# A change to a kernel

A Trainium2 kernel in raw Bass. Each change is traced through the code before it is run; then its result is given, and at the end why.

## The inputs

From the reference program:

~~~python
kernel_name = 'mk_gnn_resnorm_d4_gnn_r32_f1d2d3'
~~~

The reference program's inputs, by name, type and shape:

~~~text
x: float32 [3125, 64]
src: int32 [100000]
dst: int32 [100000]
edge_type_32: int32 [100000]
L0_gnn_W1a: float32 [64, 128]
L0_gnn_b1a: float32 [128]
L0_gnn_W1b: float32 [128, 128]
L0_gnn_b1b: float32 [128]
L0_gnn_W2a: float32 [128, 128]
L0_gnn_b2a: float32 [128]
L0_gnn_W2b: float32 [128, 64]
L0_gnn_b2b: float32 [64]
L1_gnn_relation_emb: float32 [32, 64]
L1_gnn_W: float32 [128, 64]
L2_gnn_W: float32 [64, 64]
L2_gnn_att_src: float32 [64]
L2_gnn_att_dst: float32 [64]
L2_gnn_bias: float32 [64]
L2_gnn_W_ih: float32 [192, 64]
L2_gnn_W_hh: float32 [192, 64]
L2_gnn_b_ih: float32 [192]
L2_gnn_b_hh: float32 [192]
L3_gnn_W0: float32 [3, 64, 128]
L3_gnn_b0: float32 [128]
L3_gnn_W1: float32 [3, 128, 128]
L3_gnn_b1: float32 [128]
L3_gnn_W2: float32 [3, 128, 128]
L3_gnn_b2: float32 [128]
L3_gnn_W3: float32 [3, 128, 64]
L3_gnn_b3: float32 [64]
L3_gnn_ln_g: float32 [3, 128]
L3_gnn_ln_b: float32 [3, 128]
~~~

## The kernel

This version passes the check below. Parts that the changes do not touch are left out, as marked.

~~~python
import numpy as np
from contextlib import ExitStack
import concourse.bass as bass
from concourse import mybir
F32, F16, BF16 = mybir.dt.float32, mybir.dt.float16, mybir.dt.bfloat16
I32 = mybir.dt.int32
ALU = mybir.AluOpType
ACT = mybir.ActivationFunctionType
AXX = mybir.AxisListType.X
P = 128
N, D, E, NREL = 3125, 64, 100000, 32
NB = -(-N // P)
NPAD = NB * P
NT = -(-E // P)
TG = 4
NG = -(-NT // TG)
TP = NG * TG
RB = -(-NT // P)
LAST = E - (NT - 1) * P
# ... lines 20 to 25 stand in the diff
BSTEPS = NG + NB - 1
LO = 2048.0
BIG = 1.0e30
EPS = 1e-5
SLOPE = 0.2
HELD = 6
# ... lines 32 to 35 left out
CW = 4
CHUNKS = -(-NB // CW)
PEN = 5
G3W = 3 * D
class Signal:
    def __init__(self, sem, step):
        self.sem, self.step, self.base = sem, step, 0
    def at(self, i=0):
        return self.base + (i + 1) * self.step
    def close(self, n):
        self.base += n * self.step
class Order:
    def __init__(self, eng, sem):
        self.eng, self.sem, self.n = eng, sem, 0
# ... lines 50 to 55 left out
class Kit:
    def __init__(self, nc, ctx):
        self.nc, self.ctx = nc, ctx
        self.pe, self.dve, self.act, self.pool, self.sp = nc.tensor, nc.vector, nc.scalar, nc.gpsimd, nc.sync
        self.known = {}
        self.V = Order(self.dve, ctx.enter_context(nc.semaphore("vector_order")))
        self.A = Order(self.act, ctx.enter_context(nc.semaphore("scalar_order")))
        self.G = Order(self.pool, ctx.enter_context(nc.semaphore("gpsimd_order")))
        self.stages = [(e, Order(e, ctx.enter_context(nc.semaphore(n + "_stage"))))
                       for e, n in ((self.pe, "tensor"), (self.dve, "vector"), (self.act, "scalar"), (self.pool, "gpsimd"))]
    def sig(self, name, step=1):
        if name not in self.known:
            self.known[name] = Signal(self.ctx.enter_context(self.nc.semaphore(name)), step)
        return self.known[name]
    def meet(self, names):
        engines = [{"pe": self.pe, "dve": self.dve, "act": self.act, "pool": self.pool, "sp": self.sp}[n] for n in names.split()]
        ends = [(o.sem, o.mark(e.drain())) for e, o in self.stages if e in engines]
        for e in engines:
            for sem, n in ends:
                e.wait_ge(sem, n)
class Names:
    pass
def carver(arena, start=0):
    at = [start]
    def carve(name, shape, dt):
        size = int(np.prod(shape[1:])) * mybir.dt.size(dt) // 2
        size += size % 2
        flat = arena[0:shape[0], at[0]:at[0] + size]
        at[0] += size
        flat = flat if dt == F16 else flat.bitcast(dt)
        axes = "abcd"[:len(shape) - 1]
        if len(shape) == 2:
            return flat
        return flat.rearrange(f"p ({' '.join(axes)}) -> p {' '.join(axes)}", **dict(zip(axes, shape[1:])))
    carve.at = lambda: at[0]
    return carve
def load_row(k, eng, row, least, most):
    return k.nc.values_load_multi_w_load_instructions(
        row, engines=[eng.engine], min_val=least, max_val=most,
        skip_runtime_bounds_check_because="the walk's steps stay in range by how they are counted")[1]
def constants(k, sb, first, cst):
    iota_i = first("iota_i", [P, 512], I32)
    pcol_i = first("pcol_i", [P, 1], I32)
    cst.iota = sb("iota", [P, 256], F32)
    cst.pcol = sb("pcol", [P, 1], F32)
    cst.iota16 = sb("iota16", [P, NB * WIN], F16)
    cst.ident = sb("ident", [P, P], F32)
    cst.ident16 = sb("ident16", [P, P], F16)
    cst.ones = sb("ones", [P, P], F32)
    iota_made = k.sig("iota_made")
    def on_pool(pool):
        pool.iota(iota_i[:, :], pattern=[[1, 512]], base=0, channel_multiplier=0)
        pool.iota(pcol_i[:, :], pattern=[[0, 1]], base=0, channel_multiplier=1).then_inc(iota_made.sem, 1)
    def on_dve(dve):
        dve.wait_ge(iota_made.sem, 1)
# ... lines 111 to 118 left out
    k.meet("pe dve act pool sp")
def rank_edges(k, sb, cst, psum, dram, arena, S):
    names = (("src", NPAD), ("dst", NPAD), ("edge_type_32", 0))
# ... lines 122 to 150 stand in the diff
        for m, (name, _) in enumerate(names):
            r = raw[name]
            sp.wait_ge(pad_set.sem, pad_set.at(m))
# ... lines 154 to 166 stand in the diff
            dve.wait_ge(edges_in.sem, edges_in.at(8))
            if m:
                dve.wait_ge(cols_turned.sem, cols_turned.at(m * RB - 1))
            dve.tensor_copy(rows_f[:, :, :], raw[name][:, :, :]).then_inc(cols_cast.sem, 1)
            if m == 0:
                dve.wait_ge(cols_copied.sem, cols_copied.at(RB - 1))
                V(dve.tensor_copy(col_i[:, 0, :], src_f[:, :]))
                V(dve.tensor_scalar(col_i[:, 1, :], col_i[:, 0, :], 7, None, ALU.logical_shift_right))
                dve.tensor_copy(src_a[:, :], col_i[:, 1, :])
                V(dve.tensor_copy(src_a16[:, :], col_i[:, 1, :]))
# ... lines 177 to 183 stand in the diff
                dve.wait_ge(tile_counts.sem, tile_counts.at(it))
                if it:
                    dve.wait_ge(scanned.sem, scanned.at(it - 1))
                dve.tensor_tensor_scan(flat[:, c:c + n], psum[it % 3][:, 0:n], zero[:, 0:n],
                                       flat[:, c - 1:c] if it else 0.0, ALU.add, ALU.add).then_inc(scanned.sem, 1)
            if 1 <= it <= len(wide):
                c, n = wide[it - 1]
                dve.wait_ge(scanned.sem, scanned.at(it - 1))
                dve.tensor_tensor(mine[:, it % 3, 0:n], flat[:, c:c + n], psum[3 + (it - 1) % 3][:, 0:n], ALU.add).then_inc(added.sem, 1)
# ... lines 193 to 210 stand in the diff
        V(dve.tensor_scalar(col_i[:, 1, :], col_i[:, 0, :], WIN - 1, None, ALU.bitwise_and))
# ... lines 212 to 218 stand in the diff
            for blk in range(RB):
                j = m * RB + blk
                if j >= 2:
                    pe.wait_ge(cols_copied.sem, cols_copied.at(j - 2))
                pe.transpose(psum[6 + j % 2][:, 0:P], rows_f[:, blk, :], cst.ident[:, :]).then_inc(cols_turned.sem, 1)
        for i, (c, n) in enumerate(wide):
            pe.wait_ge(one_made.sem, one_made.at((c + n - 1) // TP))
            if i >= 3:
                pe.wait_ge(scanned.sem, scanned.at(i - 3))
                pe.wait_ge(added.sem, added.at(i - 3))
            pe.matmul(psum[i % 3][:, 0:n], ones16[:, :], flat_hot[:, c:c + n], start=True, stop=True)
            pe.matmul(psum[3 + i % 3][:, 0:n], later[:, :], flat_hot[:, c:c + n], start=True, stop=True).then_inc(tile_counts.sem, 1)
    def on_act(act):
        for m in range(3):
            for blk in range(RB):
                j = m * RB + blk
# ... lines 235 to 250 stand in the diff
    on_act(k.act)
# ... lines 252 to 267 stand in the diff
    V = k.V
    def on_dve(dve):
        dve.tensor_tensor(c_row[0:1, 1:ng], first[0:1, tg:TP:tg], cst.iota16[0:1, 1:ng], ALU.add)
        dve.memset(c_row[0:1, 0:1], 0.0).then_inc(row_made.sem, 1)
        for blk in range(blocks):
# ... lines 273 to 275 left out
        for blk in range(blocks):
            V(dve.tensor_scalar(le[:, :], c_all[:, :], step[:, blk:blk + 1], None, ALU.is_le))
            V(dve.tensor_reduce(count[:, blk:blk + 1], le[:, :], axis=AXX, op=ALU.add))
        dve.drain().then_inc(counted.sem, 1)
        dve.wait_ge(turned.sem, turned.at())
        dve.tensor_scalar(count_t[:, :], psum[0][0:blocks, 0:P], -1.0, None, ALU.add).then_inc(copied.sem, 1)
        dve.wait_ge(moved.sem, moved.at(blocks - 1))
        for blk in range(blocks):
            ins = dve.tensor_tensor(j_row[0:1, blk * P:(blk + 1) * P], cst.iota[0:1, 0:P], g_row[0:1, blk * P:(blk + 1) * P], ALU.subtract)
# ... lines 285 to 291 stand in the diff
        pe.wait_ge(counted.sem, counted.at())
        pe.transpose(psum[0][0:blocks, 0:P], count[:, :], cst.ident[:, :]).then_inc(turned.sem, 1)
    def on_sp(sp):
        sp.wait_ge(copied.sem, copied.at())
        for blk in range(blocks):
            sp.dma_start(g_row[0:1, blk * P:(blk + 1) * P], count_t[blk:blk + 1, :]).then_inc(moved.sem, 16)
# ... lines 298 to 304 left out
def load_nodes(k, x, src, arena):
    padded, nodes_in = k.sig("nodes_padded"), k.sig("nodes_in", 16)
    cut = NB * NPAD * 5 // 8
    def on_dve(dve):
        dve.memset(x[:, NB - 1, :], 0.0).then_inc(padded.sem, 1)
        dve.wait_ge(nodes_in.sem, nodes_in.at(1))
        dve.memset(arena[:, 0:cut], 0.0)
    def on_sp(sp):
        sp.wait_ge(padded.sem, padded.at())
        sp.dma_start(x[:, 0:NB - 1, :], src[0:(NB - 1) * P].rearrange("(a b) d -> b a d", b=P)).then_inc(nodes_in.sem, 16)
        sp.dma_start(x[0:N - (NB - 1) * P, NB - 1, :], src[(NB - 1) * P:N]).then_inc(nodes_in.sem, 16)
    def on_act(act):
        act.wait_ge(nodes_in.sem, nodes_in.at(1))
        act.memzero(arena[:, cut:])
    on_dve(k.dve)
    on_sp(k.sp)
# ... lines 321 to 392 stand in the diff
        ins = pe.matmul(bank[:, 0:w], A[:, a, J * P:(J + 1) * P], parts[:, a, :], start=(a == 0),
                        stop=(a == NB - 1 and itself is None))
    if itself is not None:
        ins = pe.matmul(bank[:, 0:w], itself, parts[:, J, :], start=False, stop=True)
# ... lines 397 to 399 left out
    V = k.V
# ... lines 401 to 410 left out
def layer_norm(k, x, out, work, stat, f, eps=EPS):
    dve, act, V = k.dve, k.act, k.V
    nb = x.shape[1]
    mean, var = stat[:, 0, 0:nb], stat[:, 1, 0:nb]
    wide = lambda s: s.unsqueeze(2).to_broadcast([P, nb, f])
    centred, squared, ready = k.sig("norm_centred"), k.sig("norm_squared"), k.sig("root_in")
    V(dve.tensor_reduce(mean, x, axis=AXX, op=ALU.add))
# ... lines 418 to 422 left out
    V(dve.tensor_reduce(var, work, axis=AXX, op=ALU.add))
# ... lines 424 to 429 left out
    for it in range(n + max(lags)):
# ... lines 431 to 499 left out
def layer_gin(k, sb, cst, psum, dram, A, x):
    w1a, w1b = sb("w1a", [D, P], F32), sb("w1b", [P, P], F32)
    w2a, w2b = sb("w2a", [P, P], F32), sb("w2b", [P, D], F32)
    bias = sb("gin_bias", [P, 2], F32)
# ... lines 504 to 562 left out
    for s in (high, rest_made, lows):
        s.close(NB)
    k.meet("dve act pe sp")
# ... lines 566 to 592 stand in the diff
    own = carve("own_scores", [P, NB, NREL], F32)
    ht = carve("ht", [D, 2, P], F32)
    filled, turned, copied = k.sig("table_filled"), k.sig("nodes_turned"), k.sig("nodes_copied")
    made, evac, out = k.sig("nodes_made"), k.sig("table_evac"), k.sig("table_out", 16)
    parted, lessened = k.sig("table_parted"), k.sig("table_lessened")
    def on_pe(pe):
        for stage, i in lagged(NB, (0, 1)):
            if stage == 0:
                if i >= 2:
                    pe.wait_ge(copied.sem, copied.at(i - 2))
                pe.transpose(psum[i % 2][0:D, 0:P], h_in[:, i, :], cst.ident[:, :]).then_inc(turned.sem, 1)
            else:
                pe.wait_ge(copied.sem, copied.at(i))
                if i >= 4:
                    pe.wait_ge(filled.sem, filled.at(i - 4))
                pe.matmul(psum[2 + i % 4][:, 0:2 * NREL], ht[:, i % 2, :], scores_w, start=True, stop=True).then_inc(made.sem, 1)
# ... lines 609 to 635 left out
        sp.dma_start(dram["table"].rearrange("(a b) c -> b a c", b=P), rows).then_inc(out.sem, 16)
# ... lines 637 to 658 left out
    pairs, lane = carve("lane_pairs", [P, 2, 2, P], F32), carve("lane", [P, 2, P], F32)
    now, fade = carve("largest_now", [P, 4], F32), carve("fade", [P, 4], F32)
    tiles = [min(TG, NT - g * TG) for g in range(NG)]
    tails = [k.sig(f"tails{r}", 16) for r in range(8)]
    step_cols, hot_made, turned, own_made = k.sig("step_columns"), k.sig("own_hot"), k.sig("own_turned"), k.sig("own_copied")
# ... lines 664 to 666 left out
    kept, gaps, weighed, summed, added, counts = k.sig("most_kept"), k.sig("sum_gap"), k.sig("sum_weights"), k.sig("block_summed"), k.sig("block_added"), k.sig("degree_added")
    landed = lambda g: tails[g % 8].at(sum(tiles[g % 8:g + 1:8]) - 1)
    row = lambda t, at: t[:, bass.ds(at, 1), :].rearrange("p o c -> p (o c)")
    scores, lookups, lanes, rows, sums = psum[0:2], psum[2:4], psum[4], psum[5], psum[6:8]
    def on_pool(pool):
        for g in range(NG):
            if g >= 8:
                pool.wait_ge(tails[g % 8].sem, landed(g - 8))
            if g >= RG:
                pool.wait_ge(summed.sem, summed.at(g - RG + NB - 1))
            for t in range(tiles[g]):
                j = g * TG + t
                pool.indirect_dma_start(ring[:, j % (RG * TG), :], None, dram["table"],
                                        bass.IndirectOffsetOnAxis(ap=S.dst_i[:, j:j + 1], axis=0)).then_inc(tails[g % 8].sem, 16)
    def on_pe(pe):
        at_j, at_r = {}, {}
# ... lines 683 to 726 left out
        at_g, at_j, at_h = {}, {}, {}
# ... lines 728 to 769 left out
        at_j, at_a = {}, {}
# ... lines 771 to 864 left out
def attention_hop(k, arena, start, cst, psum, dram, S, scores_w, x, ent, h_in, hop):
# ... lines 866 to 868 left out
    at = carve.at()
# ... lines 870 to 874 left out
    dve, V = k.dve, k.V
    part, square = acc[:, :, 0:D], carver(arena, rest)("squares", [P, NB, D], F32)
# ... lines 877 to 895 left out
def layer_attention(k, cst, psum, dram, arena, x, S, keep):
    dve, pe, act, sp = k.dve, k.pe, k.act, k.sp
    region = (HELD * NPAD)
    spilled, restored = k.sig("adjacency_spilled", 16), k.sig("adjacency_restored", 16)
# ... lines 900 to 907 stand in the diff
    S.step_typ = keep("step_typ", [P, BSTEPS, TG], BF16)
    S.step_count = keep("step_count", [P, BSTEPS], F32)
    scores_w = keep("scores_w", [D, 2 * NREL], F32)
    first = carver(arena, region)
# ... lines 912 to 914 left out
    cst.minus_block = keep("minus_block", [P, NB], F32)
    cst.iota_st = keep("iota_st", [P, P, TG], BF16)
    cst.iota_rel = keep("iota_rel", [P, TG, NREL], BF16)
    cst.ident_b = keep("ident_b", [P, P], BF16)
    relation_in, turned, copied, made = k.sig("weights_in", 16), k.sig("nodes_turned"), k.sig("nodes_copied"), k.sig("nodes_made")
# ... lines 920 to 942 left out
        V = k.V
# ... lines 944 to 963 left out
    room = lambda st: (lambda name, shape, dt: st.enter_context(k.nc.sbuf_tensor(name, shape, dt)))
# ... lines 965 to 971 left out
def gat_attention(k, sb, cst, psum, dram, A, x, gat):
# ... lines 973 to 976 left out
    far = sb("gat_far", [P, 1], F32)
    restored = k.sig("adjacency_restored", 16)
    V = k.V
# ... lines 980 to 983 left out
        turned, copied, made, kept = k.sig("nodes_turned"), k.sig("nodes_copied"), k.sig("nodes_made"), k.sig("gat_kept")
# ... lines 985 to 1025 left out
    with ExitStack() as st:
        pen = st.enter_context(k.nc.sbuf_tensor("gat_penalty", [P, PEN, CW * P], F32))
        low = st.enter_context(k.nc.sbuf_tensor("gat_low", [P, 2, CW * P], F32))
# ... lines 1029 to 1072 left out
    rows = sb("gat_rows", [P, 2, 2, CW * P], F32)
# ... lines 1074 to 1079 left out
    steps = [(c, a) for c in range(CHUNKS) for a in range(NB)]
# ... lines 1081 to 1163 left out
    bias = sb("gat_bias", [P, D], F32)
# ... lines 1165 to 1171 left out
    V = k.V
# ... lines 1173 to 1175 left out
    turned, copied, made = k.sig("nodes_turned"), k.sig("nodes_copied"), k.sig("nodes_made")
# ... lines 1177 to 1243 left out
        part = gate[:, :, 0:D]
# ... lines 1245 to 1260 left out
    dve, pe, act, sp, V = k.dve, k.pe, k.act, k.sp, k.V
# ... lines 1262 to 1268 left out
    whole = [carver(r)("whole", [P, NB, P], F32) for r in part_room]
    cst.dinv = [root[:, i, :] for i in range(5)]
# ... lines 1271 to 1298 left out
    wide = w_now[:, :, 0:D]
# ... lines 1300 to 1313 left out
    ins = None
# ... lines 1315 to 1324 left out
    V = k.V
    w_in, gain_in, w_made = k.sig("weights_in", 16), k.sig("cheb_gain_in", 16), k.sig("cheb_w_made")
    summed, taken, h_turned, turned = k.sig("block_gathered"), k.sig("cheb_taken"), k.sig("nodes_turned"), k.sig("cheb_turned")
    copied, scaled_made, high, rest, low = k.sig("nodes_copied"), k.sig("cheb_scaled"), k.sig("split_high"), k.sig("split_rest"), k.sig("split_low")
# ... lines 1329 to 1342 left out
    wide = lambda c, n, m=P: c.unsqueeze(2).to_broadcast([P, n, m])
# ... lines 1344 to 1554 left out
    def on_pool(pool):
        def shift(q):
            layer, hop, c = turns[q]
            f, n = CHEB_CHUNKS[c]
            v, i = y[:, f:f + n, :], half(layer, c)
            if c == 0:
                pool.wait_ge(gain_in.sem, gain_in.at(2 * layer + 1))
            pool.wait_ge(normed.sem, normed.at(i))
            k.G(pool.tensor_tensor(v, v, along(gain[:, 0, :], n), ALU.mult))
            pool.tensor_tensor(v, v, along(gain[:, 1, :], n), ALU.add).then_inc(shifted.sem, 1)
        def scale(q):
            layer, hop, c = turns[q]
            f, n = CHEB_CHUNKS[c]
            i, work = half(layer, c), work_of(c, n)
            if layer < LAYERS - 1:
                pool.wait_ge(y_made.sem, y_made.at(i))
                pool.tensor_tensor(work, y[:, f:f + n, :], wide(cst.dinv[0][:, f:f + n], n), ALU.mult).then_inc(y_scaled.sem, 1)
                pool.wait_ge(y_high.sem, y_high.at(i))
                pool.tensor_tensor(work, work, broad[0][:, f:f + n, 0:P], ALU.subtract).then_inc(y_rest.sem, 1)
        for q, (layer, hop, c) in enumerate(turns):
            if hop:
                if c:
                    scale(q - 1)
                shift(q)
                if c == NC - 1:
                    scale(q)
# ... lines 1581 to 1595 left out
def cheb_last(k, rings, cst, psum, A, y, parts, w_now, b_all):
# ... lines 1597 to 1602 left out
    V = k.V
    weights, w_made = k.sig("weights_in", 16), k.sig("cheb_w_made")
    turned, copied, made, outs = k.sig("nodes_turned"), k.sig("nodes_copied"), k.sig("nodes_made"), k.sig("block_out")
# ... lines 1606 to 1681 left out
    def on_dve(dve):
        for q, (hop, c) in enumerate(turns):
            f, n = CHEB_CHUNKS[c]
            wide = lambda m: cst.dinv[m][:, f:f + n].unsqueeze(2).to_broadcast([P, n, D])
            both = psum[2][:, 0:n * P].rearrange("p (n c) -> p n c", n=n)
            now = t[:, 0:n, :]
# ... lines 1688 to 1718 left out
def store(k, x, out):
    done = k.sig("result_out", 16)
    k.sp.dma_start(out[0:(NB - 1) * P].rearrange("(a b) d -> b a d", b=P), x[:, 0:NB - 1, :]).then_inc(done.sem, 16)
    k.sp.dma_start(out[(NB - 1) * P:N], x[0:N - (NB - 1) * P, NB - 1, :]).then_inc(done.sem, 16)
    k.sp.wait_ge(done.sem, done.at(1))
def build(nc, dram, out):
    with ExitStack() as ctx:
        k = Kit(nc, ctx)
        cst, S = Names(), Names()
        def room(stack):
            return lambda name, shape, dt: stack.enter_context(nc.sbuf_tensor(name, shape, dt))
        sb = room(ctx)
        psum = [ctx.enter_context(nc.psum_tensor(f"bank{i}", [P, 512], F32)) for i in range(8)]
        arena = sb("adjacency", [P, NB * NPAD], F16)
        A = arena[:, :].rearrange("b (a n) -> b a n", a=NB)
        x_room = sb("x_nodes", [P, NB * D * 2], F16)
        x = carver(x_room)("x", [P, NB, D], F32)
        cst.stat = sb("stat", [P, 4, NB], F32)
        S.degree = sb("degree", [P, NB], F32)
# ... lines 1738 to 1757 stand in the diff
                layer_gin(k, room(st), cst, psum, dram, A, x)
        with ExitStack() as st:
# ... lines 1760 to 1765 left out
        store(k, x, out)
def scratch(nc, dram):
# ... lines 1768 to 1774 stand in the diff
          "L2_gnn_W", "L2_gnn_att_src", "L2_gnn_att_dst", "L2_gnn_bias", "L2_gnn_W_ih", "L2_gnn_W_hh", "L2_gnn_b_ih",
          "L2_gnn_b_hh",
# ... lines 1777 to 1784 left out
    arrays, dram = {}, {}
# ... lines 1786 to 1788 left out
        dram[name] = nc.dram_tensor("in_" + name, a.shape, _mybir.dt.from_np(a.dtype), kind="ExternalInput").ap()
# ... lines 1790 to 1794 left out
~~~

## The check

Each version is built for the chip and then run in the instruction-level simulator with its race detector on. The run must end, and the outputs must be finite and agree with the reference within bounds. A version can fail by a data race, a semaphore race, a deadlock, NaN or inf, wrong values, a read of memory that it has not written, or a refusal by the build. The simulator fills memory that was never written with NaN and refuses most reads of bytes that still belong to an earlier tile.

## Change 1, to the kernel above

~~~diff
--- before.py
+++ after.py
@@ -20,6 +20,8 @@
 WIN = 16
 NWIN = NPAD // WIN
 TGA = 2
+SLOTS = 5
+MAGIC = 12582912.0
 AHEAD = 8
 NGA = -(-NT // TGA)
 ASTEPS = NGA + NWIN - 1
@@ -122,29 +124,30 @@
     first = carver(arena)
     raw = {name: first("raw_" + name, [P, RB, P], I32) for name, _ in names}
     rows_f = first("rows_f", [P, RB, P], F32)
-    pad_pair = first("pad_pair", [P, 2], I32)
     col_i = first("col_i", [P, 2, TP], I32)
     cols = [first(f"col_{m}", [P, TP], F32) for m in range(3)]
     src_f, dst_f, typ_f = cols
     src_a = first("src_a", [P, TP], F32)
+    src_b = first("src_b", [P, TP], F32)
     src_a16 = first("src_a16", [P, TP], F16)
     ones16 = first("ones16", [P, P], F16)
     later = first("later", [P, P], F16)
     one_a = first("one_a", [P, NB, TP], F16)
-    counted = first("counted", [P, NB, TP], F32)
+    counted = first("counted", [P, 4 + NB * TP], F32)
     mine = sb("mine", [P, 3, 512], F32)
-    zero = sb("zeros", [P, 512], F32)
-    pos_f = sb("pos_f", [P, TP], F32)
-    pos_i, lo_i, hi_i = [sb(n, [P, TP], I32) for n in ("pos_i", "lo_i", "hi_i")]
+    starts = sb("group_starts", [P, NB * NG], F16)
+    whole = sb("start_tile", [P, 2, 512 // TG], F32)
+    zero = first("zeros", [P, 512], F32)
+    over_raw = carver(arena)
+    pos_f, place_f, tile_f = [over_raw(n, [P, TP], F32) for n in ("pos_f", "place_f", "tile_f")]
     flat_hot = one_a.rearrange("p a k -> p (a k)")
-    flat = counted.rearrange("p a k -> p (a k)")
+    flat = counted[:, 4:4 + NB * TP]
     wide = [(c, min(512, NB * TP - c)) for c in range(0, NB * TP, 512)]
-    quarter = TP // 4
     pad_set, edges_in = k.sig("pad_set"), k.sig("edges_in", 16)
-    pads_made, pads_out = k.sig("pads_made"), k.sig("pads_out", 16)
     cols_cast, cols_turned, cols_copied = k.sig("cols_cast"), k.sig("edges_turned"), k.sig("edges_copied")
-    one_made, tile_counts, scanned, added, placed = k.sig("one_made"), k.sig("tile_counts"), k.sig("scanned"), k.sig("mine_added"), k.sig("placed")
-    S.scattered = k.sig("sorted_out", 16)
+    one_made, tile_counts, scanned, added = k.sig("one_made"), k.sig("tile_counts"), k.sig("scanned"), k.sig("mine_added")
+    cleared, kept = k.sig("count_cleared"), k.sig("starts_kept")
+    starts_out, starts_in = k.sig("starts_out", 16), k.sig("starts_in", 16)
     def on_sp(sp):
         full = (RB - 1) * P
         rest = NT - 1 - full
@@ -154,13 +157,20 @@
             sp.dma_start(r[:, 0:RB - 1, :], dram[name][0:full * P].rearrange("(b q c) -> q b c", q=P, c=P)).then_inc(edges_in.sem, 16)
             sp.dma_start(r[0:rest, RB - 1, :], dram[name][full * P:(NT - 1) * P].rearrange("(q c) -> q c", c=P)).then_inc(edges_in.sem, 16)
             sp.dma_start(r[rest:rest + 1, RB - 1, 0:LAST], dram[name][(NT - 1) * P:E].rearrange("(q c) -> q c", q=1)).then_inc(edges_in.sem, 16)
-        sp.wait_ge(pads_made.sem, pads_made.at())
-        sp.dma_start(dram["sorted"].rearrange("(q k) c -> q k c", q=P)[LAST:P, NT - 1, :], pad_pair[LAST:P, :]).then_inc(pads_out.sem, 16)
+        sp.wait_ge(kept.sem, kept.at(len(wide) - 1))
+        sp.dma_start(dram["starts"].rearrange("(o a) g -> o (a g)", o=1), starts[0:1, :]).then_inc(starts_out.sem, 16)
+        sp.wait_ge(starts_out.sem, starts_out.at())
+        for slot in range(SLOTS):
+            sp.dma_start(S.tile_raw[slot:NB * SLOTS:SLOTS, :], dram["starts"]).then_inc(starts_in.sem, 16)
+    def floor_of_fifth(dve, out, x):
+        V = k.V
+        V(dve.tensor_scalar(out, x, 1.0 / SLOTS, -0.4, ALU.mult, ALU.add))
+        V(dve.tensor_scalar(out, out, MAGIC, None, ALU.add))
+        V(dve.tensor_scalar(out, out, -MAGIC, None, ALU.add))
     def on_dve(dve):
         V = k.V
-        dve.memset(pad_pair[:, 0:1], NPAD)
-        dve.memset(pad_pair[:, 1:2], 0).then_inc(pads_made.sem, 1)
         dve.memset(zero[:, :], 0.0)
+        dve.memset(counted[:, 0:4], 0.0).then_inc(cleared.sem, 1)
         dve.memset(ones16[:, :], 1.0)
         dve.tensor_scalar(later[:, :], cst.iota[:, 0:P], cst.pcol[:, :], -1.0, ALU.is_le, ALU.mult)
         for m, (name, _) in enumerate(names):
@@ -177,7 +187,8 @@
                 for a in range(NB):
                     dve.tensor_scalar(one_a[:, a, :], src_a16[:, :], float(a), None, ALU.is_equal).then_inc(one_made.sem, 1)
                 V(dve.tensor_scalar(col_i[:, 1, :], col_i[:, 0, :], 127, None, ALU.bitwise_and))
-                V(dve.tensor_copy(S.src_b[:, :], col_i[:, 1, :]))
+                dve.tensor_copy(src_b[:, :], col_i[:, 1, :])
+                V(dve.tensor_copy(S.src_b16[:, :], col_i[:, 1, :]))
         for it in range(len(wide) + 2):
             if it < len(wide):
                 c, n = wide[it]
@@ -193,18 +204,22 @@
             if it >= 2:
                 c, n = wide[it - 2]
                 dve.wait_ge(added.sem, added.at(it - 2))
+                dve.wait_ge(kept.sem, kept.at(min(it - 1, len(wide) - 1)))
                 last = k.V.mark(dve.tensor_tensor(flat[:, c:c + n], mine[:, (it - 1) % 3, 0:n], flat_hot[:, c:c + n], ALU.mult))
         dve.wait_ge(V.sem, last)
+        V(dve.tensor_reduce(pos_f[:, :], flat.rearrange("p (a k) -> p k a", a=NB), axis=AXX, op=ALU.add))
+        V(dve.tensor_copy(col_i[:, 0, :], pos_f[:, :]))
+        V(dve.tensor_scalar(col_i[:, 1, :], col_i[:, 0, :], P - 1, None, ALU.bitwise_and))
+        V(dve.tensor_copy(S.lane_of[:, :], col_i[:, 1, :]))
+        V(dve.tensor_scalar(col_i[:, 1, :], col_i[:, 0, :], 7, None, ALU.logical_shift_right))
+        V(dve.tensor_copy(tile_f[:, :], col_i[:, 1, :]))
+        floor_of_fifth(dve, place_f[:, :], tile_f[:, :])
+        V(dve.scalar_tensor_tensor(place_f[:, :], place_f[:, :], -float(SLOTS), tile_f[:, :], ALU.mult, ALU.add))
+        V(dve.scalar_tensor_tensor(S.row_of[:, :], src_a[:, :], float(SLOTS), place_f[:, :], ALU.mult, ALU.add))
         dve.wait_ge(cols_copied.sem, cols_copied.at(3 * RB - 1))
-        dve.tensor_copy(S.pair[:, :, 0], src_f[:, :])
-        dve.scalar_tensor_tensor(S.pair[:, :, 1], dst_f[:, :], float(NREL), typ_f[:, :], ALU.mult, ALU.add)
-        for q in range(4):
-            part = slice(q * quarter, (q + 1) * quarter)
-            V(dve.tensor_reduce(pos_f[:, part], counted[:, :, part].rearrange("p a k -> p k a"), axis=AXX, op=ALU.add))
-            V(dve.tensor_copy(pos_i[:, part], pos_f[:, part]))
-            dve.tensor_scalar(lo_i[:, part], pos_i[:, part], P - 1, None, ALU.bitwise_and)
-            V(dve.tensor_scalar(hi_i[:, part], pos_i[:, part], 7, None, ALU.logical_shift_right))
-            dve.scalar_tensor_tensor(S.place[:, part], lo_i[:, part], float(NT), hi_i[:, part], ALU.mult, ALU.add).then_inc(placed.sem, 1)
+        dve.tensor_scalar(S.value[:, 0, :], dst_f[:, :], -float(NPAD // 2), None, ALU.add)
+        V(dve.scalar_tensor_tensor(place_f[:, :], src_b[:, :], float(NREL), typ_f[:, :], ALU.mult, ALU.add))
+        dve.tensor_scalar(S.value[:, 1, :], place_f[:, :], -LO, None, ALU.add)
         V(dve.tensor_copy(col_i[:, 0, :], dst_f[:, :]))
         V(dve.tensor_scalar(col_i[:, 1, :], col_i[:, 0, :], 4, None, ALU.logical_shift_right))
         V(dve.tensor_copy(S.win[:, :], col_i[:, 1, :]))
@@ -212,7 +227,19 @@
         V(dve.tensor_copy(S.cell[:, :], col_i[:, 1, :]))
         V(dve.scalar_tensor_tensor(S.cell[:, :], src_a[:, :], float(WIN), S.cell[:, :], ALU.mult, ALU.add))
         V(dve.scalar_tensor_tensor(S.cell[:, :], S.win[:, :], float(NB * WIN), S.cell[:, :], ALU.mult, ALU.add))
-        dve.wait_ge(pads_out.sem, pads_out.at())
+        rows = slice(0, NB * SLOTS)
+        slot, at = place_f[rows, 0:1], pos_f[rows, 0:NG]
+        near, fifth = tile_f[rows, 0:NG], place_f[rows, 4:4 + NG]
+        floor_of_fifth(dve, place_f[rows, 1:2], cst.pcol[rows, :])
+        V(dve.scalar_tensor_tensor(slot, place_f[rows, 1:2], -float(SLOTS), cst.pcol[rows, :], ALU.mult, ALU.add))
+        dve.wait_ge(starts_in.sem, starts_in.at(SLOTS - 1))
+        V(dve.tensor_copy(at, S.tile_raw[rows, :]))
+        far = float(-(-NT // SLOTS) * SLOTS)
+        V(dve.tensor_scalar(near, at, -1.0, far, ALU.mult, ALU.add))
+        V(dve.tensor_scalar(near, near, slot, None, ALU.add))
+        floor_of_fifth(dve, fifth, near)
+        V(dve.scalar_tensor_tensor(near, fifth, -float(SLOTS), near, ALU.mult, ALU.add))
+        V(dve.tensor_tensor(S.tile_of[rows, :], at, near, ALU.add))
     def on_pe(pe):
         for m in range(3):
             pe.wait_ge(cols_cast.sem, cols_cast.at(m))
@@ -235,16 +262,21 @@
                 n = min(P, TP - blk * P)
                 act.wait_ge(cols_turned.sem, cols_turned.at(j))
                 act.activation(cols[m][:, blk * P:blk * P + n], psum[6 + j % 2][:, 0:n], ACT.Copy).then_inc(cols_copied.sem, 1)
-        act.wait_ge(pads_out.sem, pads_out.at())
     def on_pool(pool):
         for name, pad in names:
             pool.memset(raw[name][:, RB - 1, :], pad).then_inc(pad_set.sem, 1)
-        for j in range(NT):
-            if j % quarter == 0:
-                pool.wait_ge(placed.sem, placed.at(j // quarter))
-            n = P if j < NT - 1 else LAST
-            pool.indirect_dma_start(dram["sorted"], bass.IndirectOffsetOnAxis(ap=S.place[0:n, j:j + 1], axis=0),
-                                    S.pair[0:n, j, :], None).then_inc(S.scattered.sem, 16)
+        pool.wait_ge(cleared.sem, cleared.at())
+        for i, (c, n) in enumerate(wide):
+            pool.wait_ge(scanned.sem, scanned.at(i))
+            now = whole[:, i % 2, 0:n // TG]
+            if i >= 2:
+                pool.wait_ge(kept.sem, kept.at(i - 2))
+            a = -(-c // TP)
+            if a * TP < c + n:
+                pool.tensor_copy(S.block_start[:, a:a + 1], counted[:, 3 + a * TP:4 + a * TP])
+            k.G(pool.tensor_scalar(now, counted[:, 3 + c:3 + c + n:TG], 1.0 / P, -127.0 / 256.0, ALU.mult, ALU.add))
+            k.G(pool.tensor_scalar(now, now, MAGIC, None, ALU.add))
+            pool.tensor_scalar(starts[:, c // TG:(c + n) // TG], now, -MAGIC, None, ALU.add).then_inc(kept.sem, 1)
     on_sp(k.sp)
     on_dve(k.dve)
     on_pe(k.pe)
@@ -252,16 +284,16 @@
     on_pool(k.pool)
     cols_turned.close(3 * RB)
     cols_copied.close(3 * RB)
-def schedule(k, sb, cst, psum, first, tg, n_steps, tag):
+def schedule(k, sb, scratch, cst, psum, first, tg, n_steps, tag):
     blocks, ng = -(-n_steps // P), TP // tg
-    c_row = sb("c_row" + tag, [1, ng], F32)
-    c_all = sb("c_all" + tag, [P, ng], F32)
-    le = sb("le" + tag, [P, ng], F32)
-    count = sb("count" + tag, [P, blocks], F32)
-    step = sb("step" + tag, [P, blocks], F32)
-    count_t = sb("count_t" + tag, [blocks, P], F32)
-    g_row = sb("g_row" + tag, [1, blocks * P], F32)
-    j_row = sb("j_row" + tag, [1, blocks * P], F32)
+    c_row = scratch("c_row" + tag, [1, ng], F32)
+    c_all = scratch("c_all" + tag, [P, ng], F32)
+    le = scratch("le" + tag, [P, ng], F32)
+    count = scratch("count" + tag, [P, blocks], F32)
+    step = scratch("step" + tag, [P, blocks], F32)
+    count_t = scratch("count_t" + tag, [blocks, P], F32)
+    g_row = scratch("g_row" + tag, [1, blocks * P], F32)
+    j_row = scratch("j_row" + tag, [1, blocks * P], F32)
     table = sb("table" + tag, [1, 2, blocks * P], I32)
     row_made, spread, counted = k.sig("walk_row_made"), k.sig("walk_spread"), k.sig("walk_counted")
     turned, copied, moved = k.sig("walk_turned"), k.sig("walk_copied"), k.sig("walk_moved", 16)
@@ -285,7 +317,7 @@
         V(ins)
         dve.tensor_scalar(table[0:1, 0, :], g_row[0:1, :], float(tg), None, ALU.mult)
         for blk in range(blocks):
-            dve.tensor_scalar(table[0:1, 1, blk * P:(blk + 1) * P], j_row[0:1, blk * P:(blk + 1) * P], float(blk * P), None, ALU.add)
+            dve.tensor_scalar(table[0:1, 1, blk * P:(blk + 1) * P], j_row[0:1, blk * P:(blk + 1) * P], float(blk * P), float(n_steps - ng), ALU.add, ALU.min)
     def on_pe(pe):
         pe.wait_ge(row_made.sem, row_made.at())
         pe.matmul(psum[0][:, 0:ng], cst.ones[0:1, :], c_row[0:1, :], start=True, stop=True).then_inc(spread.sem, 1)
@@ -321,72 +353,171 @@
     on_act(k.act)
 def build_adjacency(k, sb, cst, psum, A, S):
     A4 = A[:, :, :].rearrange("b a (j w) -> b a j w", w=WIN)
-    table = schedule(k, sb, cst, psum, S.win, TGA, ASTEPS, "_a")
-    k.meet("dve act pe")
-    RING, TURN = 3, 12
-    one_b = sb("src_hot", [P, RING, TGA, P], F16)
-    one_c = sb("cell_hot", [P, RING, TGA, NB * WIN], F16)
-    first_cell = sb("first_cell", [P, NWIN], F32)
-    halves = [(0, NB // 2), (NB // 2, NB)]
-    hot_made, hot_read = k.sig("cells_hot"), k.sig("cells_read")
+    table = S.steps
+    RING, TURN, EACH, AHEAD_R, CELLS = 3, 12, 3, 4, 6
+    ROWS, LEFT = NB * SLOTS, NT - 768
+    iota_2 = sb("iota_2", [P, NB * WIN, TGA], F16)
+    iota_4 = sb("iota_4", [P, P, TG], F16)
+    iota_t = sb("iota_t", [P, NT], F16)
+    one_b = sb("src_hot", [P, RING, P, TGA], F16)
+    one_c = sb("cell_hot", [P, RING, NB * WIN, TGA], F16)
+    cell = sb("cell_near", [P, CELLS, TGA], F16)
+    minus_first = sb("minus_first", [P, NWIN], F32)
+    over_sorted, over_base, over_win = carver(S.sorted_room), carver(S.base_room), carver(S.win_room)
+    lane_value, lane_hot = over_sorted("lane_value", [P, 2, 2, P, TG], F16), over_sorted("lane_hot", [P, 2, P, TG], F16)
+    tile_hot = over_base("tile_hot", [P, 2, NT], F16)
+    row_hot, part = over_win("row_hot", [P, 2, ROWS, TG], F16), over_win("sorted_part", [P, 2, 2 * P], F16)
+    nought = sb("nought", [P, P], F16)
+    cells_made, hot_made, hot_read = k.sig("cells_related"), k.sig("cells_hot"), k.sig("cells_read")
     done, copied = k.sig("cells_done"), k.sig("cells_copied")
-    rounds = ASTEPS // TURN * TURN
-    def dve_turn(dve, first, n):
+    group_hot, group_valued, group_read = k.sig("group_hot"), k.sig("group_valued"), k.sig("group_read")
+    part_made, part_copied, set_up, iota_made = k.sig("part_made"), k.sig("part_copied"), k.sig("sort_set_up"), k.sig("tiles_iota")
+    sort_done = k.sig("sort_done")
+    rounds = ASTEPS // TURN
+    part_v, left_v, high_v, low_v = psum[3][:, 0:2 * P], psum[4], psum[5], psum[6:8]
+    def dve_turn(dve, turn, n):
+        first = turn * TURN
         at_g = load_row(k, dve, table[0:1, 0, bass.ds(first, n)], 0, TP - TGA)
-        at_j = load_row(k, dve, table[0:1, 1, bass.ds(first, n)], 0, NWIN - 1)
         for i in range(n):
             r = i % RING
             dve.wait_ge(hot_read.sem, i + 1)
-            for t in range(TGA):
-                dve.tensor_scalar(one_b[:, r, t, :], cst.iota16[:, 0:P], S.src_b[:, bass.ds(at_g[i], TGA)][:, t:t + 1], None, ALU.is_equal)
-            for t in range(TGA):
-                ins = dve.tensor_scalar(one_c[:, r, t, :], cst.iota16[:, 0:NB * WIN], first_cell[:, bass.ds(at_j[i], 1)],
-                                        S.cell[:, bass.ds(at_g[i], TGA)][:, t:t + 1], ALU.add, ALU.is_equal)
-            ins.then_inc(hot_made.sem, 1)
+            dve.tensor_tensor(one_b[:, r], iota_2[:, 0:P, :], S.src_b16[:, bass.ds(at_g[i], TGA)].unsqueeze(1).to_broadcast([P, P, TGA]), ALU.is_equal)
+            dve.wait_ge(cells_made.sem, i + 1)
+            dve.tensor_tensor(one_c[:, r], iota_2[:, :, :], cell[:, i % CELLS, :].unsqueeze(1).to_broadcast([P, NB * WIN, TGA]),
+                              ALU.is_equal).then_inc(hot_made.sem, 1)
+            if i % EACH == EACH - 1:
+                g = i // EACH
+                at = turn * (TURN // EACH) + g
+                b = g % 2
+                dve.wait_ge(group_read.sem, g + 1)
+                dve.tensor_tensor(row_hot[:, b], iota_4[:, 0:ROWS, :], S.row_of[:, bass.ds(at * TG, TG)].unsqueeze(1).to_broadcast([P, ROWS, TG]), ALU.is_equal)
+                dve.tensor_scalar(tile_hot[0:ROWS, b, :], iota_t[0:ROWS, :], S.tile_of[0:ROWS, bass.ds(at, 1)], None, ALU.is_equal)
+                dve.tensor_tensor(lane_hot[:, b], iota_4[:, :, :], S.lane_of[:, bass.ds(at * TG, TG)].unsqueeze(1).to_broadcast([P, P, TG]),
+                                  ALU.is_equal).then_inc(group_hot.sem, 1)
         dve.sem_inc(hot_read.sem, -n)
-    def pe_turn(pe, first, n):
+        dve.sem_inc(cells_made.sem, -n)
+        if n >= EACH:
+            dve.sem_inc(group_read.sem, -(n // EACH))
+    def pe_part(pe, b, read, last=False):
+        for v in range(2):
+            lanes = part[0:ROWS, 1 - b, v * P:(v + 1) * P]
+            ins = pe.matmul(left_v[:, v * LEFT:(v + 1) * LEFT], lanes, tile_hot[0:ROWS, 1 - b, 768:NT], start=False, stop=last and v == 1)
+        ins.then_inc(part_made.sem, 1)
+        for v in range(2):
+            lanes = part[0:ROWS, 1 - b, v * P:(v + 1) * P]
+            pe.matmul(low_v[v][:, :], lanes, tile_hot[0:ROWS, 1 - b, 0:512], start=False, stop=last)
+            ins = pe.matmul(high_v[:, v * 256:(v + 1) * 256], lanes, tile_hot[0:ROWS, 1 - b, 512:768], start=False, stop=last and v == 1)
+        ins.then_inc(read.sem, 1)
+    def pe_turn(pe, turn, n):
+        first = turn * TURN
         at_j = load_row(k, pe, table[0:1, 1, bass.ds(first, n)], 0, NWIN - 1)
         for i in range(n):
             r = i % RING
             pe.wait_ge(hot_made.sem, i + 1)
-            for h, (a0, a1) in enumerate(halves):
-                for t in range(TGA):
-                    ins = pe.matmul(psum[2 * r + h][:, 0:(a1 - a0) * WIN], one_b[:, r, t, :], one_c[:, r, t, a0 * WIN:a1 * WIN],
-                                    start=(t == 0), stop=False)
+            for t in range(TGA):
+                ins = pe.matmul(psum[r][:, 0:NB * WIN], one_b[:, r, :, t], one_c[:, r, :, t], start=(t == 0), stop=False)
             ins.then_inc(hot_read.sem, 1)
-            for h, (a0, a1) in enumerate(halves):
-                pe.wait_ge(copied.sem, 2 * i + h + 1)
-                pe.matmul(psum[2 * r + h][:, 0:(a1 - a0) * WIN], cst.ident16[:, :], A4[:, a0:a1, bass.ds(at_j[i], 1), :],
-                          start=False, stop=True).then_inc(done.sem, 1)
+            pe.wait_ge(copied.sem, i + 1)
+            pe.matmul(psum[r][:, 0:NB * WIN], cst.ident16[:, :], A4[:, :, bass.ds(at_j[i], 1), :], start=False, stop=True).then_inc(done.sem, 1)
+            if i % EACH == EACH - 1:
+                g = i // EACH
+                b = g % 2
+                pe.wait_ge(group_valued.sem, g + 1)
+                pe.wait_ge(part_copied.sem, g + 1)
+                for t in range(TG):
+                    pe.matmul(part_v[0:ROWS, :], row_hot[:, b, :, t], lane_value[:, b, :, :, t], start=(t == 0), stop=(t == TG - 1))
+                pe_part(pe, b, group_read)
         pe.sem_inc(hot_made.sem, -n)
-        pe.sem_inc(copied.sem, -2 * n)
-    def act_turn(act, first, n):
+        pe.sem_inc(copied.sem, -n)
+        if n >= EACH:
+            pe.sem_inc(group_valued.sem, -(n // EACH))
+            pe.sem_inc(part_copied.sem, -(n // EACH))
+    def act_cell(act, at_g, at_j, slot):
+        act.activation(cell[:, slot, :], S.cell[:, bass.ds(at_g, TGA)], ACT.Identity, bias=minus_first[:, bass.ds(at_j, 1)]).then_inc(cells_made.sem, 1)
+    def act_turn(act, turn, n):
+        first = turn * TURN
         at_j = load_row(k, act, table[0:1, 1, bass.ds(first, n)], 0, NWIN - 1)
+        next_g = load_row(k, act, table[0:1, 0, bass.ds(first + AHEAD_R, n)], 0, TP - TGA)
+        next_j = load_row(k, act, table[0:1, 1, bass.ds(first + AHEAD_R, n)], 0, NWIN - 1)
         for i in range(n):
-            r = i % RING
-            for h, (a0, a1) in enumerate(halves):
-                act.wait_ge(done.sem, 2 * i + h + 1)
-                act.activation(A4[:, a0:a1, bass.ds(at_j[i], 1), :],
-                               psum[2 * r + h][:, 0:(a1 - a0) * WIN].rearrange("b (a o w) -> b a o w", w=WIN, o=1), ACT.Copy).then_inc(copied.sem, 1)
-        act.sem_inc(done.sem, -2 * n)
+            act.wait_ge(done.sem, i + 1)
+            act.activation(A4[:, :, bass.ds(at_j[i], 1), :], psum[i % RING][:, 0:NB * WIN].rearrange("b (a o w) -> b a o w", w=WIN, o=1),
+                           ACT.Copy).then_inc(copied.sem, 1)
+            act_cell(act, next_g[i], next_j[i], (i + AHEAD_R) % CELLS)
+            if i % EACH == EACH - 1:
+                g = i // EACH
+                act.wait_ge(part_made.sem, g + 1)
+                act.activation(part[0:ROWS, g % 2, :], part_v[0:ROWS, :], ACT.Copy).then_inc(part_copied.sem, 1)
+        act.sem_inc(done.sem, -n)
+        if n >= EACH:
+            act.sem_inc(part_made.sem, -(n // EACH))
+    def pool_turn(pool, turn, n):
+        for g in range(n // EACH):
+            b = g % 2
+            pool.wait_ge(group_hot.sem, g + 1)
+            value = S.value[:, :, bass.ds((turn * (TURN // EACH) + g) * TG, TG)].unsqueeze(2).to_broadcast([P, 2, P, TG])
+            pool.tensor_tensor(lane_value[:, b], lane_hot[:, b].unsqueeze(1).to_broadcast([P, 2, P, TG]), value, ALU.mult).then_inc(group_valued.sem, 1)
+        pool.sem_inc(group_hot.sem, -(n // EACH))
     def on_dve(dve):
-        k.V(dve.tensor_scalar(first_cell[:, :], cst.iota[:, 0:NWIN], float(NB * WIN), None, ALU.mult))
+        dve.tensor_scalar(minus_first[:, :], cst.iota16[:, 0:NWIN], -float(NB * WIN), None, ALU.mult).then_inc(iota_made.sem, 1)
+        dve.tensor_copy(iota_2[:, :, :], cst.iota16[:, :].unsqueeze(2).to_broadcast([P, NB * WIN, TGA]))
+        dve.tensor_copy(iota_4[:, :, :], cst.iota16[:, 0:P].unsqueeze(2).to_broadcast([P, P, TG]))
+        dve.tensor_copy(iota_t[:, 0:NB * WIN], cst.iota16[:, :])
+        dve.tensor_scalar(iota_t[:, NB * WIN:NT], cst.iota16[:, 0:NT - NB * WIN], float(NB * WIN), None, ALU.add)
+        dve.memset(nought[:, :], 0.0)
+        dve.memset(tile_hot[:, 1, :], 0.0)
+        dve.memset(part[:, 1, :], 0.0)
+        dve.drain().then_inc(set_up.sem, 1)
+        dve.wait_ge(set_up.sem, set_up.at())
         dve.sem_inc(hot_read.sem, RING)
-        with dve.Fori(0, rounds, TURN) as first:
-            dve_turn(dve, first, TURN)
-        dve_turn(dve, rounds, ASTEPS - rounds)
+        dve.sem_inc(group_read.sem, 1)
+        with dve.Fori(0, rounds) as turn:
+            dve_turn(dve, turn, TURN)
+        dve_turn(dve, rounds, ASTEPS - rounds * TURN)
     def on_pe(pe):
-        pe.sem_inc(copied.sem, 2)
-        with pe.Fori(0, rounds, TURN) as first:
-            pe_turn(pe, first, TURN)
-        pe_turn(pe, rounds, ASTEPS - rounds)
+        pe.sem_inc(copied.sem, 1)
+        pe.sem_inc(part_copied.sem, 1)
+        pe.wait_ge(set_up.sem, set_up.at())
+        for out, n in ((low_v[0], 512), (low_v[1], 512), (high_v, 512), (left_v, 2 * LEFT)):
+            pe.matmul(out[:, 0:n], nought[:, :], iota_t[:, 0:n], start=True, stop=False)
+        with pe.Fori(0, rounds) as turn:
+            pe_turn(pe, turn, TURN)
+        pe_turn(pe, rounds, ASTEPS - rounds * TURN)
+        pe.wait_ge(part_copied.sem, 1)
+        pe_part(pe, NG % 2, sort_done, True)
     def on_act(act):
-        with act.Fori(0, rounds, TURN) as first:
-            act_turn(act, first, TURN)
-        act_turn(act, rounds, ASTEPS - rounds)
+        act.wait_ge(iota_made.sem, iota_made.at())
+        at_g = load_row(k, act, table[0:1, 0, 0:AHEAD_R], 0, TP - TGA)
+        at_j = load_row(k, act, table[0:1, 1, 0:AHEAD_R], 0, NWIN - 1)
+        for i in range(AHEAD_R):
+            act_cell(act, at_g[i], at_j[i], i)
+        with act.Fori(0, rounds) as turn:
+            act_turn(act, turn, TURN)
+        act_turn(act, rounds, ASTEPS - rounds * TURN)
+        act.wait_ge(sort_done.sem, sort_done.at())
+        for v in range(2):
+            act.activation(S.sorted[:, v, 0:512], low_v[v][:, :], ACT.Copy)
+            act.activation(S.sorted[:, v, 512:768], high_v[:, v * 256:(v + 1) * 256], ACT.Copy)
+            act.activation(S.sorted[:, v, 768:NT], left_v[:, v * LEFT:(v + 1) * LEFT], ACT.Copy)
+    def on_pool(pool):
+        with pool.Fori(0, rounds) as turn:
+            pool_turn(pool, turn, TURN)
     on_dve(k.dve)
     on_pe(k.pe)
     on_act(k.act)
+    on_pool(k.pool)
+def block_bases(k, sb, S):
+    pool, G = k.pool, k.G
+    place, beyond = sb("place", [P, NT], F32), sb("beyond", [P, NT], F16)
+    G(pool.iota(S.base[:, :].bitcast(I32), pattern=[[P, NT]], base=0, channel_multiplier=1))
+    G(pool.tensor_copy(place[:, :], S.base[:, :].bitcast(I32)))
+    G(pool.memset(S.base[:, :], 0.0))
+    for a in range(1, NB):
+        G(pool.tensor_scalar(beyond[:, :], place[:, :], S.block_start[:, a:a + 1], None, ALU.is_ge))
+        ins = pool.tensor_tensor(S.base[:, :], S.base[:, :], beyond[:, :], ALU.add)
+        if a < NB - 1:
+            G(ins)
+    ins.then_inc(k.sig("bases_made").sem, 1)
 def block_sum(pe, A, parts, J, bank, itself=None):
     w = parts.shape[2]
     for a in range(NB):
@@ -566,27 +697,31 @@
     k.V(k.dve.tensor_tensor(res[:, :, :], res[:, :, :], b_all[:, P:P + D].unsqueeze(1).to_broadcast([P, NB, D]), ALU.add))
     layer_norm(k, res[:, :, :], x[:, :, :], scrap, cst.stat, D)
     k.meet("dve act pe sp")
-def sorted_edges(k, dram, keep, first, S):
-    sp, dve, V = k.sp, k.dve, k.V
-    pair = first("sorted_pair", [P, NT, 2], I32)
+def sorted_edges(k, cst, keep, first, S):
+    dve, V = k.dve, k.V
     S.src_f, S.typ_f = keep("sorted_src", [P, TP], F32)[:, :], keep("sorted_type", [P, TP], F32)[:, :]
     S.dst_i = keep("sorted_dst", [P, TP], I32)[:, :]
     tmp_i = first("tmp_i", [P, 2, TP], I32)
     S.first_a = first("sorted_block", [P, TP], F32)
-    pads_out, sorted_in = k.sig("pads_out", 16), k.sig("sorted_in", 16)
-    sp.wait_ge(S.scattered.sem, S.scattered.at(NT - 1))
-    sp.wait_ge(pads_out.sem, pads_out.at())
-    sp.dma_start(pair, dram["sorted"].rearrange("(q k) c -> q k c", q=P)).then_inc(sorted_in.sem, 16)
+    tmp = first("beyond_last", [P, 1], F32)
+    bases = k.sig("bases_made")
+    values, base = first("values", [P, 2, NT], F32), first("bases", [P, NT], F32)
+    dve.tensor_copy(values[:, :, :], S.sorted[:, :, :])
+    dve.wait_ge(bases.sem, bases.at())
+    V(dve.tensor_copy(base[:, :], S.base[:, :]))
     dve.memset(S.src_f[:, NT:TP], float(NPAD))
     dve.memset(S.typ_f[:, NT:TP], 0.0)
     dve.memset(S.first_a[:, NT:TP], float(NB))
-    dve.wait_ge(sorted_in.sem, sorted_in.at())
-    dve.tensor_copy(S.src_f[:, 0:NT], pair[:, :, 0])
-    V(dve.tensor_scalar(tmp_i[:, 0, 0:NT], pair[:, :, 0], 7, None, ALU.logical_shift_right))
-    dve.tensor_copy(S.first_a[:, 0:NT], tmp_i[:, 0, 0:NT])
-    V(dve.tensor_scalar(tmp_i[:, 1, 0:NT], pair[:, :, 1], NREL - 1, None, ALU.bitwise_and))
+    dve.tensor_scalar(S.dst_i[:, 0:NT], values[:, 0, :], float(NPAD // 2), None, ALU.add)
+    V(dve.tensor_scalar(tmp_i[:, 0, 0:NT], values[:, 1, :], LO, None, ALU.add))
+    V(dve.tensor_scalar(tmp_i[:, 1, 0:NT], tmp_i[:, 0, 0:NT], NREL - 1, None, ALU.bitwise_and))
     dve.tensor_copy(S.typ_f[:, 0:NT], tmp_i[:, 1, 0:NT])
-    V(dve.tensor_scalar(S.dst_i[:, 0:NT], pair[:, :, 1], 5, None, ALU.logical_shift_right))
+    V(dve.tensor_scalar(tmp_i[:, 0, 0:NT], tmp_i[:, 0, 0:NT], 5, None, ALU.logical_shift_right))
+    V(dve.tensor_copy(S.src_f[:, 0:NT], tmp_i[:, 0, 0:NT]))
+    V(dve.scalar_tensor_tensor(S.src_f[:, 0:NT], base[:, :], float(P), S.src_f[:, 0:NT], ALU.mult, ALU.add))
+    dve.tensor_copy(S.first_a[:, 0:NT], base[:, :])
+    V(dve.tensor_scalar(tmp[:, :], cst.pcol[:, :], float(LAST), float(NPAD), ALU.is_ge, ALU.mult))
+    V(dve.tensor_tensor(S.src_f[:, NT - 1:NT], S.src_f[:, NT - 1:NT], tmp[:, :], ALU.max))
 def hop_tables(k, carve, scratch_at, cst, psum, dram, scores_w, own_parts, h_in):
     rows = carve("table_rows", [P, NB, ROW], F32)
     carve = scratch_at
@@ -900,8 +1035,8 @@
     for e in (sp, dve, act, k.pool, pe):
         e.wait_ge(spilled.sem, spilled.at())
     k.meet("pe dve act pool sp")
-    sorted_edges(k, dram, keep, carver(arena, region), S)
-    S.walk = schedule(k, keep, cst, psum, S.first_a, TG, BSTEPS, "_b")
+    sorted_edges(k, cst, keep, carver(arena, region), S)
+    S.walk = schedule(k, keep, keep, cst, psum, S.first_a, TG, BSTEPS, "_b")
     S.slots = keep("walk_slots", [1, S.walk.shape[2]], I32)
     S.walk_f, S.slots_f, S.lap = [keep(n, [1, S.walk.shape[2]], F32) for n in ("walk_groups", "walk_slots_f", "walk_lap")]
     S.step_src = keep("step_src", [P, BSTEPS, TG], BF16)
@@ -1738,20 +1873,28 @@
         constants(k, sb, carver(arena), cst)
         with ExitStack() as early:
             es = room(early)
-            S.pair = es("pair", [P, TP, 2], I32)
-            S.place = es("place", [P, TP], I32)
-            early_cols = early.enter_context(ExitStack())
-            S.win, S.cell, S.src_b = [early_cols.enter_context(nc.sbuf_tensor("edge_" + n, [P, TP], F32))
-                                      for n in ("window", "cell", "src_partition")]
-            with ExitStack() as st:
-                rank_edges(k, room(st), cst, psum, dram, arena, S)
-            k.meet("dve act pe sp")
-            load_nodes(k, x, dram["x"], arena)
-            k.meet("dve act pe sp")
-            with ExitStack() as st:
-                build_adjacency(k, room(st), cst, psum, A, S)
-            k.meet("dve act pe sp")
-            early_cols.close()
+            S.sorted_room, S.base_room = es("sorted_room", [P, 4 * NT], F16), es("base_room", [P, 2 * NT], F16)
+            S.sorted = carver(S.sorted_room)("sorted_values", [P, 2, NT], F32)
+            S.base = carver(S.base_room)("sorted_base", [P, NT], F32)
+            S.block_start = es("block_start", [P, NB], F32)
+            with ExitStack() as cols:
+                cs = room(cols)
+                S.win_room = cs("window_room", [P, 2 * TP], F16)
+                S.win, S.cell = carver(S.win_room)("edge_window", [P, TP], F32), cs("edge_cell", [P, TP], F32)
+                S.src_b16, S.row_of, S.lane_of = [cs("edge_" + n, [P, TP], F16) for n in ("src_partition", "row", "lane")]
+                S.value = cs("edge_values", [P, 2, TP], F16)
+                S.tile_of, S.tile_raw = cs("tile_of", [P, NG], F32), cs("tile_raw", [P, NG], F16)
+                with ExitStack() as st:
+                    rank_edges(k, room(st), cst, psum, dram, arena, S)
+                k.meet("dve act pe sp pool")
+                S.steps = schedule(k, cs, carver(arena), cst, psum, S.win, TGA, ASTEPS, "_a")
+                k.meet("dve act pe sp pool")
+                load_nodes(k, x, dram["x"], arena)
+                k.meet("dve act pe sp pool")
+                with ExitStack() as st:
+                    build_adjacency(k, room(st), cst, psum, A, S)
+                k.meet("dve act pe sp pool")
+            block_bases(k, es, S)
             spilled = k.sig("adjacency_spilled", 16)
             k.act.dma_start(dram["adjacency"], arena[:, HELD * NPAD:]).then_inc(spilled.sem, 16)
             with ExitStack() as st:
@@ -1768,7 +1911,7 @@
     dram["table"] = nc.dram_tensor("dram_table", (NPAD, ROW), F32, kind="Internal").ap()
     dram["nodes"] = nc.dram_tensor("dram_nodes", (P, NB, D), F32, kind="Internal").ap()
     dram["adjacency"] = nc.dram_tensor("dram_adjacency", (P, (NB - HELD) * NPAD), F16, kind="Internal").ap()
-    dram["sorted"] = nc.dram_tensor("dram_sorted", (NT * P, 2), I32, kind="Internal").ap()
+    dram["starts"] = nc.dram_tensor("dram_starts", (NB, NG), F16, kind="Internal").ap()
 INPUTS = ["x", "src", "dst", "edge_type_32",
           "L0_gnn_W1a", "L0_gnn_b1a", "L0_gnn_W1b", "L0_gnn_b1b", "L0_gnn_W2a", "L0_gnn_b2a", "L0_gnn_W2b", "L0_gnn_b2b",
           "L1_gnn_relation_emb", "L1_gnn_W",
~~~

### Trace

1. The diff, hunk by hunk.
 - Constants: `SLOTS = 5`, `MAGIC`.
 - `rank_edges`: pads and scatter go. New `src_b`, `counted` with 4 lead columns, `starts`, `whole`, aliases `pos_f/place_f/tile_f` over `raw`, new pool loop, DRAM `starts`, signals `count_cleared`, `starts_kept`, `starts_out`, `starts_in`.
 - `schedule`: scratch operand and a `min` on row 1 of the table.
 - `build_adjacency`: banks 0-2 for cells, 3 for `part_v`, 4 to 7 for the sort, with new semaphores and a pool stream.
 - `block_bases` is new, and `sorted_edges` reads `S.sorted` and `S.base`.
 - `build`: new rooms and meets. DRAM `sorted` becomes `starts`.

2. Constants: NB=25, NPAD=3200, NT=782, TP=784, NG=196, LAST=32, RB=7, NWIN=200, NGA=391, ASTEPS=590, rounds=49 (588 steps, 2 left), ROWS=125, LEFT=14. Groups handled: 49*4=196=NG.

3. Arena in `rank_edges`, bytes: raw 10752, rows_f 3584, col_i 6272, cols 9408, src_a and src_b 6272, src_a16 1568, ones16 and later 512, one_a 39200, counted 78416, zero 2048; total 158032 of 160000. The aliases take 9408 inside raw's 10752. DVE writes them after its own casts of `raw`, each behind `edges_in.at(8)`.

4. Do scan, pool read and overwrite collide? There are 39 chunks, the last with n=144. Pool chunk i waits `scanned.at(i)` and reads `counted[3+c...]`, which includes the last element of chunk i-1. DVE multiplies chunk it-2 only after `kept.at(min(it-1, 38))`, so pool has finished chunk it-1. At it=2 it waits for chunk 1, whose scan ran at it=1; at it=40 the clamp gives 38. No cycle. `counted[3]` is the zero guarded by `cleared`.

5. Start tiles: count/128 - 127/256 stays within 0.496 of the floor, and MAGIC rounds it. Fifths: r/5-0.4 stays within 0.4. `starts` holds at most 781, exact in F16. SP waits `kept` chunk 38, writes DRAM, waits `starts_out`, then five loads fill partitions slot, slot+5, up to 124; DVE waits all 80. `tile_of` = at + ((slot-at) mod 5), with far=785 divisible by 5. A group's 512 edges span at most 5 tiles per block, so each (row, lane) gets one edge.

6. Values: dst-1600 lies in -1600..1600, and src_b*32+type-2048 in -2048..2047. Both are exact in F16. Pads have block 25, row 125, outside `row_hot`'s 0..124, so they add nothing.

7. Does `min(n_steps - ng)` damage the walk? For `_a` it is 590-392=198, below NWIN-1=199. The largest real window is 3124//16=195, so the clamp touches only empty windows. Pads need j=201 to match `one_c`, which is never reached. For `_b` it is 220-196=24=NB-1. Look-ahead reads reach entry 593 of 640.

8. Cell loop. `cells_made` gets 4 at the start. ACT at step i writes slot (i+4)%6 after `done` i+1; that slot held cell i-2, already used. `hot_read` starts at 3 and `copied` at 1, so PE's read of A4 waits the previous write-back. Each subtraction follows a wait for at least that amount: `copied` reaches 12 before -12, `part_copied` 4 before -4, `group_read` 4 before -4.

9. Group loop. Group 0: `group_read`=1 lets DVE write slot 0; pool multiplies after `group_hot`; PE waits `group_valued` 1 and `part_copied` 1, fills bank 3, then uses part[1] and tile_hot[1], both memset before `set_up`. ACT copies bank 3 after `part_made`, whose matmul follows the bank 3 matmuls; the Trainium skill says matmuls complete in program order. Group 1: DVE needs `group_read` 2, PE `part_copied` 2. Middle group g: DVE overwrites tile_hot[g%2] after PE's read of it in group g-1. Last: local b=1, and the final `pe_part(NG % 2)` reads slot 1 after `part_copied` 1. A cycle? Of ACT's own work, ACT's wait for `part_made` g needs only what ACT issued before it, copy g-1 included. It closes.

10. PSUM accumulation. Zero matmuls with `start=True` cover 512, 512, 512 and 28 columns; later ones use `start=False`. The Trainium skill's PSUM page says such a write adds where the bit is set, so both halves of banks 4 and 5 accumulate. No second start touches banks 4-7. ACT reads them after `sort_done`.

11. Overlays: lane_value+lane_hot 3072 of 3128 elements, tile_hot 1564 of 1564, row_hot+part 1512 of 1568. `S.win` is last read in `schedule`, ahead of a meet. ACT writes `S.sorted` over lane buffers after the last PE read, and pool's reads precede that through `group_valued`.

12. SBUF, bytes. Base: arena 160000, x 6400, stat and degree 500, constants 3108 = 170008. Early rooms 9484; columns 15288 → 194780. Rank adds mine 6144, starts 9800, whole 1024 = 211748. Adjacency adds table 5120 and 11604 = 211504. The limit is about 208 KiB, about 212,800; about 1,000 remain, so rounding to 32 bytes per tensor fits. In GIN, early memory is 14176 against 9408 before; GIN's size is in omitted lines.

13. `block_bases`: place = 128t+p, counted against `block_start`; each dependent pool pair goes through G, and the end increments `bases_made`. tile_hot was released by the meet.

14. Is `S.sorted` still alive? The early stack closes after GIN, and `sorted_edges` runs later with `keep` tensors starting likely at the same bytes. It copies `S.sorted` and, after `bases_made`, `S.base` into arena scratch before the first memset of `S.src_f`; V waits on the base copy. The preceding meet includes pool, so `place` and `beyond` are finished. Unused lanes give src at most 3136, raised to 3200 by `max`, and dst 1600, a valid row.

15. Operands. The pool product has three free dims, F16, all SBUF. `tile_of` pointer is F32. ACT now loads 36 registers per turn; whether they fit is not shown by the printed lines, and the Trainium skill does not say.

16. Weighing: no fault found. The riskiest access is the read of `S.sorted` after its room closed, closed by `dve.tensor_copy(values[:, :, :], S.sorted[:, :, :])` standing before the memsets. Residual risk lies in space for GIN and ACT registers. A pass is forecast.

Verdict before the run: it passes the check (chance of passing: 74 in 100).

### Result

The version passed the check. It also gave the right result on a Trainium2 chip.

## Why change 1 passed

A near version failed with a data race:

~~~text
RaceCondition: Single-core race (core 0)
READ(sorted_room) without proper synchronization with prior op WRITE(sorted_src) which is DVE instruction #2142, but this READ is only synchronized with DVE instructions through #2141.
Prior Instruction I-5157 : DVE Memset wait:S[gpsimd_stage]>=6 out=[dt.float32@sorted_src_set+782:[[784, 128], [1, 2]]] mode=Const constant=1162346496 
[cut]
~~~

From that version to this one:

~~~diff
--- before.py
+++ after.py
@@ -706,16 +706,19 @@
     tmp = first("beyond_last", [P, 1], F32)
     bases = k.sig("bases_made")
+    values, base = first("values", [P, 2, NT], F32), first("bases", [P, NT], F32)
+    dve.tensor_copy(values[:, :, :], S.sorted[:, :, :])
+    dve.wait_ge(bases.sem, bases.at())
+    V(dve.tensor_copy(base[:, :], S.base[:, :]))
     dve.memset(S.src_f[:, NT:TP], float(NPAD))
     dve.memset(S.typ_f[:, NT:TP], 0.0)
     dve.memset(S.first_a[:, NT:TP], float(NB))
-    dve.tensor_scalar(S.dst_i[:, 0:NT], S.sorted[:, 0, :], float(NPAD // 2), None, ALU.add)
-    V(dve.tensor_scalar(tmp_i[:, 0, 0:NT], S.sorted[:, 1, :], LO, None, ALU.add))
+    dve.tensor_scalar(S.dst_i[:, 0:NT], values[:, 0, :], float(NPAD // 2), None, ALU.add)
+    V(dve.tensor_scalar(tmp_i[:, 0, 0:NT], values[:, 1, :], LO, None, ALU.add))
     V(dve.tensor_scalar(tmp_i[:, 1, 0:NT], tmp_i[:, 0, 0:NT], NREL - 1, None, ALU.bitwise_and))
     dve.tensor_copy(S.typ_f[:, 0:NT], tmp_i[:, 1, 0:NT])
     V(dve.tensor_scalar(tmp_i[:, 0, 0:NT], tmp_i[:, 0, 0:NT], 5, None, ALU.logical_shift_right))
     V(dve.tensor_copy(S.src_f[:, 0:NT], tmp_i[:, 0, 0:NT]))
-    dve.wait_ge(bases.sem, bases.at())
-    V(dve.scalar_tensor_tensor(S.src_f[:, 0:NT], S.base[:, :], float(P), S.src_f[:, 0:NT], ALU.mult, ALU.add))
-    dve.tensor_copy(S.first_a[:, 0:NT], S.base[:, :])
+    V(dve.scalar_tensor_tensor(S.src_f[:, 0:NT], base[:, :], float(P), S.src_f[:, 0:NT], ALU.mult, ALU.add))
+    dve.tensor_copy(S.first_a[:, 0:NT], base[:, :])
     V(dve.tensor_scalar(tmp[:, :], cst.pcol[:, :], float(LAST), float(NPAD), ALU.is_ge, ALU.mult))
     V(dve.tensor_tensor(S.src_f[:, NT - 1:NT], S.src_f[:, NT - 1:NT], tmp[:, :], ALU.max))
~~~

The easiest place to break is the hand-over in `sorted_edges`. `S.sorted` and `S.base` live in rooms of the `early` stack, which closes after GIN; the `keep` tensors made later can receive the same SBUF bytes.

The near version's message shows it for `sorted_src` and `sorted_room`. Its prior write is a DVE memset to `sorted_src` at element 782, two per partition, constant 1162346496, the bits of 3200.0. That is `dve.memset(S.src_f[:, NT:TP], float(NPAD))`. The unordered party is a read of `sorted_room`. The reader is cut off: likely one of the two `tensor_scalar` lines that took `S.sorted` directly, after the memset. Such a read comes after its input has been overwritten, so ordering alone would not restore it.

The differing lines save the data first: `dve.tensor_copy(values[:, :, :], S.sorted[:, :, :])`, then `dve.wait_ge(bases.sem, bases.at())` and `V(dve.tensor_copy(base[:, :], S.base[:, :]))`, all ahead of the memsets. The copies go to `first`, which is arena scratch, and the V wait stands between the copies and the first overwrite. Every later line that took `S.sorted` or `S.base` now reads `values` or `base`.

The deciding rule, that old data must be read out before a new owner of the bytes writes, comes from the code's scoping and the message.

The trace in hindsight. Step 14 decided it: it saw that the `keep` tensors likely start on the closed rooms' bytes, and named the copy that stands before the memsets. The near version's message confirms the overlap of `sorted_src` with `sorted_room`. The recounts agree: 158032 arena bytes, 211748 and 211504 SBUF bytes, 39 chunks, 590 steps, 3136 as the largest unused source. 

The result settles the two doubts left open in steps 12 and 15: GIN's space with 14176 early bytes, which rested on left-out lines, and the 36 registers that ACT loads per turn. Both fit. The pass on the chip is a separate result that agrees.

To carry over. When a change keeps results in a scoped room that closes before they are read, check that they are copied out, with a completed wait, before the first write to any tensor allocated after the close.
